# A change to a kernel

A Trainium2 kernel in Tile. Each change is traced through the code before it is run; then its result is given, and at the end why.

## The inputs

The reference program's inputs, by name, type and shape:

~~~text
L0_attn_x: float32 [4, 2048, 512]
L0_attn_ocr_context: float32 [4, 1024, 512]
L0_attn_Wq: float32 [512, 512]
L0_attn_bq: float32 [512]
L0_attn_Wk: float32 [512, 512]
L0_attn_bk: float32 [512]
L0_attn_Wv: float32 [512, 512]
L0_attn_bv: float32 [512]
L0_attn_Wo: float32 [512, 512]
L0_attn_bo: float32 [512]
L0_attn_ocr_bias: float32 [512]
L0_ffn_weight: float32 [512, 512]
L0_ffn_bias: float32 [512]
~~~

## The kernel

This version passes the check below.

~~~python
import math
from collections import deque
from contextlib import ExitStack
import concourse.bass as bass
import concourse.tile as tile
from concourse import mybir
from concourse._compat import with_exitstack
from concourse.masks import make_identity
F32 = mybir.dt.float32
F32R = mybir.dt.float32r
I32 = mybir.dt.int32
F8 = mybir.dt.float8e4
AF = mybir.ActivationFunctionType
ALU = mybir.AluOpType
AX = mybir.AxisListType
PSUM = bass.MemoryType.PSUM
DRAM = bass.MemoryType.DRAM
P = 128
D = 512
KC = D // P
NH = 16
HD = 32
GH = 4
NG = NH // GH
NBK = 512
EPS = 1e-5
SCALE = 1.0 / math.sqrt(HD)
BAND = 2
BAND_VAL = 0.1
LAG = 2
POOL_COLS = 1408
CH = (0, 2)
OFF = 8
PB = 6
WB = dict(x=2, x1=2, kh=2, kl=2, avs=1, qh=2, ql=2, xd=1)
EDGE = dict(x="p", xn="p", x1="ks", xd="qs")
def _band_factors():
    want = float(BAND_VAL) * math.sqrt(HD)
    best = None
    for a in range(2048, 4096):
        b = round(want * 4096 * 4096 / a)
        if 1024 <= b < 4096:
            e = abs(a * b / (4096.0 * 4096.0) - want)
            if best is None or e < best[0]:
                best = (e, a / 4096.0, b / 4096.0)
    return best[1], best[2]
@with_exitstack
def block_kernel(ctx: ExitStack, tc: tile.TileContext, x, wq, wk, wv, wo, wf,
                 bq, bk, ob, bv, bo, bf, out):
    nc = tc.nc
    B, S, _ = x.shape
    NT = S // P
    NQ = S // NBK
    TB = NBK // P
    TOK = 256
    const = ctx.enter_context(tc.tile_pool(name="const", bufs=1))
    wpool = ctx.enter_context(tc.tile_pool(name="wpool", bufs=2))
    kp = ctx.enter_context(tc.tile_pool(name="kp", bufs=4))
    qp = ctx.enter_context(tc.tile_pool(name="qp", bufs=2))
    h4 = ctx.enter_context(tc.tile_pool(name="h4", bufs=1))
    pp = ctx.enter_context(tc.tile_pool(name="pp", bufs=PB))
    accp = ctx.enter_context(tc.tile_pool(name="accp", bufs=2))
    vgp = ctx.enter_context(tc.tile_pool(name="vgp", bufs=4))
    xtp = ctx.enter_context(tc.tile_pool(name="xtp", bufs=2))
    wk2 = ctx.enter_context(tc.tile_pool(name="wk2", bufs=1))
    sm = ctx.enter_context(tc.tile_pool(name="sm", bufs=2))
    dr = ctx.enter_context(tc.tile_pool(name="dr", bufs=2, space=DRAM))
    dr1 = ctx.enter_context(tc.tile_pool(name="dr1", bufs=1, space=DRAM))
    ps_t = ctx.enter_context(tc.tile_pool(name="ps_t", bufs=3, space=PSUM))
    ps_s = ctx.enter_context(tc.tile_pool(name="ps_s", bufs=3, space=PSUM))
    ps_a = ctx.enter_context(tc.tile_pool(name="ps_a", bufs=1, space=PSUM))
    ps_m = ctx.enter_context(tc.tile_pool(name="ps_m", bufs=1, space=PSUM))
    def raw(t):
        return t.bitcast(F32)
    edge = dict(on=True, i=0)
    def big(pool, tag, dt=F32):
        return pool.tile([P, GH, NBK], dt, tag=tag, name=tag)
    def w2k(tag, dt=F32, bufs=None, shape=None):
        where = EDGE.get(tag) if edge["on"] else None
        if where == "p":
            return pp.tile([P, 2, NBK], dt, tag="p", name=tag)[:, 0, :]
        if where:
            return big(kp if where == "ks" else qp, where, dt)[:, 0, :]
        return wk2.tile(shape or [P, D], dt, tag=tag, name=tag, bufs=bufs or WB.get(tag, 1))
    def mbank():
        if edge["on"]:
            edge["i"] += 1
            pool, tag = ((ps_m, "m"), (ps_t, "t"), (ps_t, "t"), (ps_a, "a"), (ps_t, "t"))[edge["i"] % 5]
        else:
            pool, tag = ps_m, "m"
        return pool.tile([P, D], F32, tag=tag, name="mb")
    def mbank3():
        return mbank().rearrange("p (k t) -> p k t", k=KC)
    ident = const.tile([P, P], F32, name="ident")
    make_identity(nc, ident)
    ones = const.tile([P, HD], F32, name="ones")
    nc.gpsimd.memset(ones, 1.0)
    fa, fb = _band_factors()
    bandi = const.tile([P, P], F32R, name="bandi")
    nc.vector.tensor_scalar(bandi, ident, fa, None, op0=ALU.mult)
    BW = P + 2 * BAND
    bandf = wk2.tile([P, BW], F32, tag="rb", name="bandf")
    nc.gpsimd.memset(bandf, fb)
    nc.gpsimd.affine_select(bandf, bandf, pattern=[[1, BW]], base=0, channel_multiplier=-1,
                            compare_op=ALU.is_ge, fill=0.0)
    nc.gpsimd.affine_select(bandf, bandf, pattern=[[-1, BW]], base=2 * BAND, channel_multiplier=1,
                            compare_op=ALU.is_ge, fill=0.0)
    bandb = const.tile([P, BW], F32R, name="bandb")
    nc.vector.tensor_copy(bandb, bandf)
    bqt = const.tile([P, KC], F32, name="bqt")
    bkt = const.tile([P, KC], F32, name="bkt")
    obt = const.tile([P, KC], F32, name="obt")
    nc.sync.dma_start(bqt, bq)
    nc.sync.dma_start(bkt, bk)
    nc.sync.dma_start(obt, ob)
    nc.vector.tensor_add(bqt, bqt, obt)
    bvt = const.tile([P, KC], F32, name="bvt")
    bot = const.tile([P, D], F32, name="bot")
    bft = const.tile([P, D], F32, name="bft")
    nc.scalar.dma_start(bvt, bv)
    nc.scalar.dma_start(bot, bo)
    nc.scalar.dma_start(bft, bf)
    negd = dr1.tile([1, GH * NBK], F32, name="negd")
    negs = wk2.tile([1, GH, P], F32, tag="qh", name="negs", bufs=WB["qh"])
    nc.vector.memset(negs, -1.0)
    for i in range(TB):
        nc.sync.dma_start(negd[:, i * D:(i + 1) * D], negs.rearrange("o h p -> o (h p)"))
    def split(hi, lo, src):
        nc.scalar.copy(hi, src)
        nc.vector.tensor_tensor(lo, src, hi, op=ALU.subtract)
    wd = {}
    def prep_chunk(name, src, k, hi, lo):
        if name not in wd:
            wd[name] = dr1.tile([2, P, KC, D], F32, name=f"w_{name}")
        d = wd[name]
        t = w2k("x")
        nc.sync.dma_start(t, src[k * P:(k + 1) * P, :])
        split(hi, lo, t)
        nc.sync.dma_start(d[0, :, k, :], raw(hi))
        nc.sync.dma_start(d[1, :, k, :], raw(lo))
        return t
    def prep_weight(name, src, W):
        for k in range(KC):
            prep_chunk(name, src, k, W[0][:, k, :], W[1][:, k, :])
    def prep_out():
        ps = [None]
        def one(k):
            if k == 0:
                ps[0] = mbank()
            t = prep_chunk("o", wo, k, w2k("qh", F32R), w2k("ql", F32R))
            rep = w2k("xn", shape=[P, P])
            nc.vector.tensor_copy(rep, bvt[:, k:k + 1].to_broadcast([P, P]))
            nc.tensor.matmul(ps[0], rep, t, start=k == 0, stop=k == KC - 1)
            if k == KC - 1:
                nc.vector.tensor_add(bot, bot, ps[0])
        def both():
            for k in range(KC):
                one(k)
        return [both]
    def new_W():
        t = wpool.tile([P, 2, KC, D], F32R, tag="W", name="W")
        return t[:, 0], t[:, 1]
    def load_weight(name):
        W = new_W()
        for i in range(2):
            nc.sync.dma_start(raw(W[i]), wd[name][i])
        return W
    inv = 64.0 / 7.5
    def tt(o, a, b, op):
        nc.vector.tensor_tensor(o, a, b, op=op)
    def block_max(src):
        amax = sm.tile([P, NH], F32, tag="amax", name="amax")
        nc.vector.tensor_reduce(amax, blk(src), axis=AX.X, op=ALU.max, apply_absolute_value=True)
        return amax
    def residual(d, num, q, s, sh, sl, tmp, qh, ql):
        nc.vector.tensor_copy(qh, q)
        tt(ql, q, qh, ALU.subtract)
        for i, (u, v) in enumerate(((qh, sh), (qh, sl), (ql, sh), (ql, sl))):
            if v is None:
                continue
            if isinstance(v, float):
                nc.vector.tensor_scalar(tmp, u, v, None, op0=ALU.mult)
            else:
                tt(tmp, u, v, ALU.mult)
            tt(d, d if i else num, tmp, ALU.subtract)
    def exact_scale(amax):
        def t16(tag, dt=F32):
            return sm.tile([P, NH], dt, tag=tag, name=tag, bufs=1)
        q = t16("e_q")
        nc.vector.tensor_scalar(q, amax, inv, None, op0=ALU.mult)
        d = t16("e_d")
        residual(d, amax, q, None, 7.5 / 64.0, None, t16("e_t"), t16("e_h", F32R), t16("e_l"))
        s64 = sm.tile([P, NH], F32, tag="s64", name="s64")
        nc.vector.scalar_tensor_tensor(s64, d, inv, q, op0=ALU.mult, op1=ALU.add)
        nc.vector.tensor_scalar_max(s64, s64, 64.0e-30)
        sh = t16("e_sh", F32R)
        nc.vector.tensor_copy(sh, s64)
        sl = t16("e_sl")
        tt(sl, s64, sh, ALU.subtract)
        ri = t16("e_ri")
        nc.vector.reciprocal(ri, s64)
        return s64, sh, sl, ri
    def bc(s64):
        return s64.unsqueeze(2).to_broadcast([P, NH, 32])
    def blk(t):
        return t.rearrange("p (b e) -> p b e", e=32)
    def ffn_weight_steps():
        dd = dr1.tile([2, P, KC, D], F32, name="w_f")
        wd["f"] = dd
        for o in range(KC):
            t = w2k("x")
            nc.sync.dma_start(t, wf[o * P:(o + 1) * P, :])
            sb, sh, sl, ri = exact_scale(block_max(t))
            yield
            tq = w2k("xn")
            d = w2k("x1")
            tt(blk(tq), blk(t), bc(ri), ALU.mult)
            qh = w2k("ah", F32R)
            ql = w2k("al")
            tmp = w2k("xd")
            nc.scalar.copy(qh, tq)
            tt(ql, tq, qh, ALU.subtract)
            yield
            for i, (u, v) in enumerate(((qh, sh), (qh, sl), (ql, sh), (ql, sl))):
                tt(blk(tmp), blk(u), bc(v), ALU.mult)
                tt(d, d if i else t, tmp, ALU.subtract)
                if i % 2:
                    yield
            tt(blk(d), blk(d), bc(ri), ALU.mult)
            tt(tq, tq, d, ALU.add)
            q1 = w2k("q8", F8)
            nc.vector.tensor_copy(q1, tq, saturate=False)
            yield
            tl = w2k("x1")
            nc.vector.tensor_scalar(tl, tq, -(2.0 ** -14), None, op0=ALU.add)
            q2 = w2k("q8b", F8)
            nc.vector.tensor_copy(q2, tl, saturate=False)
            sq = w2k("xd")
            tt(sq, q1, q2, ALU.add)
            tie = w2k("al")
            nc.vector.scalar_tensor_tensor(tie, tq, 2.0, sq, op0=ALU.mult, op1=ALU.is_equal)
            yield
            dq = w2k("ah")
            tt(dq, q2, q1, ALU.subtract)
            tt(dq, dq, tie, ALU.mult)
            tt(dq, dq, q1, ALU.add)
            wdq = w2k("xd")
            tt(blk(wdq), blk(dq), bc(sb), ALU.mult)
            yield
            pt = mbank3()
            for k in range(KC):
                nc.tensor.transpose(pt[:, k, :], wdq[:, k * P:(k + 1) * P], ident)
            hi = w2k("qh", F32R, shape=[P, KC, P])
            lo = w2k("ql", F32R, shape=[P, KC, P])
            split(hi, lo, pt)
            nc.sync.dma_start(dd[0, :, :, o * P:(o + 1) * P], raw(hi))
            nc.sync.dma_start(dd[1, :, :, o * P:(o + 1) * P], raw(lo))
            yield
    def steps(make, count):
        box = []
        def step():
            if not box:
                box.append(make())
            next(box[0], None)
        def last():
            if not box:
                box.append(make())
            for _ in box[0]:
                pass
        return [step] * (count - 1) + [last]
    def whole(gen):
        for _ in gen:
            pass
    def ln_stats(srcs):
        n = len(srcs)
        mv = sm.tile([P, n, nc.vector.BN_AGGR_DIM], F32, tag="mv", name="mv")
        for i, src in enumerate(srcs):
            st = sm.tile([P, nc.vector.BN_STATS_DIM], F32, tag="st", name="st")
            nc.vector.bn_stats(st, src)
            nc.vector.bn_aggr(mv[:, i, :], st)
        return mv
    def ln_rstd(mv):
        n = mv.shape[1]
        ve = sm.tile([P, n], F32, tag="ve", name="ve")
        nc.vector.tensor_scalar_add(ve, mv[:, :, 1], EPS)
        rs = sm.tile([P, n], F32, tag="rstd", name="rstd")
        ri = rs.bitcast(I32)
        nc.vector.tensor_single_scalar(ri, ve.bitcast(I32), 1, op=ALU.logical_shift_right)
        nc.vector.tensor_scalar(ri, ri, -1, 0x5F3759DF, op0=ALU.mult, op1=ALU.add)
        w = sm.tile([P, n], F32, tag="rw", name="rw")
        for _ in range(3):
            tt(w, rs, rs, ALU.mult)
            tt(w, w, ve, ALU.mult)
            nc.vector.tensor_scalar(w, w, -0.5, 1.5, op0=ALU.mult, op1=ALU.add)
            tt(rs, rs, w, ALU.mult)
        return rs
    def ln_apply(dst, src, mv, rs, i):
        nc.vector.tensor_scalar(dst, src, mv[:, i, 0:1], rs[:, i:i + 1], op0=ALU.subtract, op1=ALU.mult)
    PASSES = ((0, 0), (0, 1), (1, 0))
    scr = {}
    def new_batch(b):
        scr[b] = dict(
            q=(dr.tile([D, S], F32, tag="qh", name=f"qh{b}"), dr.tile([D, S], F32, tag="ql", name=f"ql{b}")),
            k=(dr.tile([D, S], F32, tag="kh", name=f"kh{b}"), dr.tile([D, S], F32, tag="kl", name=f"kl{b}")),
            v=dr.tile([S, D], F32, tag="v", name=f"v{b}"),
            ao=(dr.tile([D, S], F32, tag="aoh", name=f"aoh{b}"), dr.tile([D, S], F32, tag="aol", name=f"aol{b}")),
        )
    NTK = S // TOK
    PT = TOK // P
    def new_xT():
        return xtp.tile([P, 2, KC, TOK], F32R, tag="xT", name="xT")
    def token_load(b, n):
        xs = []
        for i in range(PT):
            xt = w2k("x")
            r0 = n * TOK + i * P
            nc.sync.dma_start(xt, x[b, r0:r0 + P, :])
            xs.append(xt)
        return xs
    def token_stats(xs):
        mv = ln_stats(xs)
        return mv, ln_rstd(mv)
    def token_turn(xs, mv, rs, xT):
        for i in range(PT):
            xn = w2k("xn")
            ln_apply(xn, xs[i], mv, rs, i)
            pt = mbank3()
            for k in range(KC):
                nc.tensor.transpose(pt[:, k, :], xn[:, k * P:(k + 1) * P], ident)
            split(xT[:, 0, :, i * P:(i + 1) * P], xT[:, 1, :, i * P:(i + 1) * P], pt)
            if i < PT - 1:
                yield
    def project_qk(b, W, xT, which, n, m):
        s = scr[b][which]
        ps = mbank()[:, :TOK]
        i = 0
        for k in range(KC):
            for (a, c) in PASSES:
                nc.tensor.matmul(ps, W[a][:, k, m * P:(m + 1) * P], xT[:, c, k, :],
                                 start=i == 0, stop=i == 3 * KC - 1)
                i += 1
            if k == 1:
                yield
        bias = (bqt if which == "q" else bkt)[:, m:m + 1]
        hi = w2k("kh", F32R, shape=[P, TOK])
        lo = w2k("kl", F32R, shape=[P, TOK])
        nc.scalar.activation(hi, ps, AF.Identity, bias=bias)
        nc.vector.scalar_tensor_tensor(lo, ps, bias, hi, op0=ALU.add, op1=ALU.subtract)
        cols = slice(n * TOK, (n + 1) * TOK)
        nc.sync.dma_start(s[0][m * P:(m + 1) * P, cols], raw(hi))
        nc.sync.dma_start(s[1][m * P:(m + 1) * P, cols], raw(lo))
    def project_v(b, W, xT, n, i):
        ps = mbank()
        j = 0
        for k in range(KC):
            for (a, c) in PASSES:
                nc.tensor.matmul(ps, xT[:, a, k, i * P:(i + 1) * P], W[c][:, k, :],
                                 start=j == 0, stop=j == 3 * KC - 1)
                j += 1
            if k < KC - 1:
                yield
        v = wk2.tile([P, D], F32, tag="x1", name="v", bufs=WB["x1"])
        nc.scalar.copy(v, ps)
        r0 = n * TOK + i * P
        nc.sync.dma_start(scr[b]["v"][r0:r0 + P, :], v)
    def new_xTd():
        return dr1.tile([NTK, P, 2, KC, TOK], F32, tag="xTd", name="xTd")
    def phase1_tasks(b):
        new_batch(b)
        st = {}
        def begin():
            st["q"] = load_weight("q")
            st["k"] = load_weight("k")
            st["xTd"] = new_xTd()
            st["xs"] = token_load(b, 0)
        def stats(n):
            st["mr"] = token_stats(st["xs"])
        def turn(n):
            st["xT"] = new_xT()
            yield from token_turn(st["xs"], *st["mr"], st["xT"])
            nc.sync.dma_start(st["xTd"][n], raw(st["xT"]))
            if n + 1 < NTK:
                st["xs"] = token_load(b, n + 1)
        def reload(n):
            st["xv", n] = new_xT()
            nc.sync.dma_start(raw(st["xv", n]), st["xTd"][n])
        def vv(n, i):
            if i == 0:
                if n == 0:
                    st["v"] = load_weight("v")
                    reload(0)
                if n + 1 < NTK:
                    reload(n + 1)
            yield from project_v(b, st["v"], st["xv", n], n, i)
        tasks = [begin]
        for n in range(NTK):
            tasks.append(lambda n=n: stats(n))
            tasks += steps(lambda n=n: turn(n), 2)
            for m in range(KC):
                for w in "qk":
                    tasks += steps(lambda n=n, m=m, w=w: project_qk(b, st[w], st["xT"], w, n, m), 2)
        for n in range(NTK):
            for i in range(PT):
                tasks += steps(lambda n=n, i=i: vv(n, i), KC)
        return tasks
    def phase3_tasks(b, ns, st):
        tiles = [t for n in ns for t in range(n * TB, (n + 1) * TB)]
        def load(t):
            xt = w2k("x")
            nc.sync.dma_start(xt, x[b, t * P:(t + 1) * P, :])
            aa = [w2k("ah", F32R, shape=[P, KC, P]), w2k("al", F32R, shape=[P, KC, P])]
            for i in range(2):
                nc.sync.dma_start(raw(aa[i]),
                                  scr[b]["ao"][i][:, t * P:(t + 1) * P].rearrange("(k p) t -> p k t", p=P))
            st["in", t] = xt, aa
        def begin():
            if "o" not in st:
                st["o"] = load_weight("o")
                st["f"] = load_weight("f")
            load(tiles[0])
        def linear(aa, W, ps):
            j = 0
            for k in range(KC):
                for (a, c) in PASSES:
                    nc.tensor.matmul(ps, aa[a][:, k, :], W[c][:, k, :], start=j == 0, stop=j == 3 * KC - 1)
                    j += 1
                if k < KC - 1:
                    yield
        def attn_out(t):
            xt, aa = st.pop(("in", t))
            ps = mbank()
            yield from linear(aa, st["o"], ps)
            if t + 1 in tiles:
                load(t + 1)
            nc.vector.tensor_add(xt, xt, bot)
            x1 = w2k("x1")
            nc.vector.tensor_add(x1, ps, xt)
            st["x1", t] = x1
        def rstd(t):
            mv = ln_stats([st["x1", t - 1], st["x1", t]])
            rs = ln_rstd(mv)
            for i in range(2):
                st["ln", t - 1 + i] = mv, rs, i
        def quant(t):
            x1 = st["x1", t]
            xn = w2k("xn")
            ln_apply(xn, x1, *st.pop(("ln", t)))
            nc.vector.tensor_add(x1, x1, bft)
            sb = sm.tile([P, NH], F32, tag="s64", name="s64")
            nc.vector.tensor_scalar(sb, block_max(xn), inv, 64.0e-30, op0=ALU.mult, op1=ALU.max)
            ri = sm.tile([P, NH], F32, tag="ri", name="ri")
            nc.vector.reciprocal(ri, sb)
            q8 = w2k("q8", F8)
            nc.vector.tensor_tensor(blk(q8), blk(xn), bc(ri), op=ALU.mult, saturate=False)
            xd = w2k("xd")
            nc.vector.tensor_tensor(blk(xd), blk(q8), bc(sb), op=ALU.mult)
            st["xd", t] = xd
        def ffn(t):
            xd = st.pop(("xd", t))
            x1 = st.pop(("x1", t))
            pt = mbank3()
            for k in range(KC):
                nc.tensor.transpose(pt[:, k, :], xd[:, k * P:(k + 1) * P], ident)
            aa = [w2k("qh", F32R, shape=[P, KC, P]), w2k("ql", F32R, shape=[P, KC, P])]
            split(aa[0], aa[1], pt)
            ps = mbank()
            yield
            yield from linear(aa, st["f"], ps)
            nc.vector.tensor_add(x1, ps, x1)
            nc.sync.dma_start(out[b, t * P:(t + 1) * P, :], x1)
        tasks = [begin]
        for t in tiles[::2]:
            tasks += steps(lambda t=t: attn_out(t), KC)
            tasks += steps(lambda t=t: attn_out(t + 1), KC)
            tasks.append(lambda t=t: rstd(t + 1))
            tasks.append(lambda t=t: quant(t))
            tasks.append(lambda t=t: quant(t + 1))
            tasks += steps(lambda t=t: ffn(t), KC + 1)
            tasks += steps(lambda t=t: ffn(t + 1), KC + 1)
        return tasks
    class RowMax:
        UNITS = TB * NQ
        def __init__(self, b, g, n, kmem):
            self.kmem = kmem
            self.b, self.g, self.n = b, g, n
            self.q = h4.tile([P, NBK], F32R, tag="q4", name="q4", bufs=2)
            nc.sync.dma_start(raw(self.q), scr[b]["q"][0][g * P:(g + 1) * P, n * NBK:(n + 1) * NBK])
            self.mx = sm.tile([P, GH, TB, NQ], F32, tag="mx", name="mx")
            self.i = 0
        def kpair(self, j):
            key = (self.b, self.g, j)
            if key not in self.kmem:
                k = h4.tile([P, 2 * NBK], F32R, tag="k4", name="k4", bufs=3)
                nc.sync.dma_start(raw(k), scr[self.b]["k"][0][self.g * P:(self.g + 1) * P,
                                                               2 * j * NBK:(2 * j + 2) * NBK])
                self.kmem[key] = k
            return self.kmem[key]
        def prefetch(self):
            for j in range(NQ // 2):
                self.kpair(j)
        def half(self):
            i = self.i
            self.i += 1
            hp, u = i % 2, i // 2
            j, qt, kp2 = u % 2, (u // 2) % TB, u // (2 * TB)
            k = self.kpair(kp2)
            kc = 2 * kp2 + j
            for hh in (2 * hp, 2 * hp + 1):
                r = slice(HD * hh, HD * hh + HD)
                ps = ps_s.tile([P, NBK], F32, tag="s", name="pss")
                nc.tensor.matmul(ps, self.q[r, qt * P:(qt + 1) * P], k[r, j * NBK:(j + 1) * NBK],
                                 start=True, stop=True)
                o = self.mx[:, hh, qt, kc:kc + 1]
                if hh in CH:
                    if j == 0:
                        if hh == 0:
                            self.cp = w2k("cp", shape=[P, len(CH), NBK], bufs=1)
                        nc.scalar.copy(self.cp[:, CH.index(hh), :], ps)
                    else:
                        c = self.cp[:, CH.index(hh), :]
                        nc.vector.tensor_tensor_scan(c, ps, c, -3.0e38, op0=ALU.max, op1=ALU.max)
                        if hh == CH[-1]:
                            st = CH[1] if len(CH) > 1 else 1
                            nc.vector.tensor_copy(self.mx[:, 0:hh + 1:st, qt, 2 * kp2:2 * kp2 + 2],
                                                  self.cp[:, :, NBK - 1:NBK].to_broadcast([P, len(CH), 2]))
                else:
                    nc.vector.tensor_reduce(o, ps, axis=AX.X, op=ALU.max)
        def finish(self, qs):
            c = sm.tile([P, GH * TB], F32, tag="c", name="c")
            nc.vector.tensor_reduce(c, self.mx.rearrange("p h t k -> p (h t) k"), axis=AX.X, op=ALU.max)
            pt = mbank()[:GH * TB, :P]
            nc.tensor.transpose(pt, c, ident)
            cT = sm.tile([GH * TB, P], F32R, tag="cT", name="cT")
            nc.vector.tensor_copy(cT, pt)
            nc.sync.dma_start(raw(qs)[3 * HD:3 * HD + 1].rearrange("o h (t j) -> o (h t) j", j=P), raw(cT))
    def load_q(b, g, n):
        q = big(qp, "qs", F32R)[:HD * 3 + 1]
        for r, src in enumerate((0, 1, 0)):
            v = scr[b]["q"][src][g * P:(g + 1) * P, n * NBK:(n + 1) * NBK]
            nc.sync.dma_start(raw(q)[r * HD:(r + 1) * HD], v.rearrange("(h d) s -> d h s", d=HD))
        return q
    def load_k(b, g, j):
        k = big(kp, "ks", F32R)[:HD * 3 + 1]
        for r, src in enumerate((0, 0, 1)):
            v = scr[b]["k"][src][g * P:(g + 1) * P, j * NBK:(j + 1) * NBK]
            nc.sync.dma_start(raw(k)[r * HD:(r + 1) * HD], v.rearrange("(h d) s -> d h s", d=HD))
        nc.sync.dma_start(raw(k)[3 * HD:3 * HD + 1].rearrange("o h s -> o (h s)"), negd)
        return k
    def load_v(b, g, j):
        v = vgp.tile([P, TB, P], F32, tag="vg", name="vg")
        nc.sync.dma_start(v, scr[b]["v"][j * NBK:(j + 1) * NBK, g * P:(g + 1) * P].rearrange("(t p) f -> p t f", p=P))
        return v
    def exp_half(qs, ks, n, t, hp, between):
        pt = pp.tile([P, 2, NBK], F32, tag="p", name="p")
        lo_q = t * P - BAND
        a, z = max(lo_q, n * NBK), min(t * P + P + BAND, (n + 1) * NBK)
        kk = slice((t % TB) * P, (t % TB) * P + P)
        for j in range(2):
            ps = ps_t.tile([P, NBK], F32, tag="t", name="pst")
            h = 2 * hp + j
            nc.tensor.matmul(ps, ks[:, h, kk], qs[:, h, :], start=True, stop=z <= a)
            if z > a:
                nc.tensor.matmul(ps[:, a - n * NBK:z - n * NBK], bandi, bandb[:, a - lo_q:z - lo_q],
                                 start=False, stop=True)
            nc.scalar.activation(pt[:, j, :], ps, AF.Exp, scale=SCALE)
            between(h)
        return pt
    new_batch(0)
    W0 = {}
    for w, src in (("k", wk), ("q", wq)):
        W0[w] = new_W()
        prep_weight(w, src, W0[w])
    xTd = new_xTd()
    xTs = []
    for n in range(NTK):
        xs = token_load(0, n)
        mr = token_stats(xs)
        if n < 4:
            xT = big(kp, "ks", F32R)
        elif n < 6:
            xT = big(accp, "acc", F32R)
        if n < 6:
            xT = xT.rearrange("p h s -> p (h s)").rearrange("p (a k t) -> p a k t", a=2, k=KC)
        else:
            xT = new_xT()
        xTs.append(xT)
        whole(token_turn(xs, *mr, xT))
        nc.scalar.dma_start(xTd[n], raw(xT))
        for w in "kq":
            whole(project_qk(0, W0[w], xT, w, n, 0))
        if n == 1:
            W0["v"] = big(qp, "qs", F32R), big(qp, "qs", F32R)
            prep_weight("v", wv, W0["v"])
    def first_rest():
        tasks = []
        st = {}
        def reload(n):
            st[n] = new_xT()
            nc.sync.dma_start(raw(st[n]), xTd[n])
        for n in range(NTK):
            for m in range(1, KC):
                def qk(n=n, m=m):
                    if m == 1:
                        if n == 0:
                            reload(0)
                        if n + 1 < NTK:
                            reload(n + 1)
                    for w in "qk":
                        yield from project_qk(0, W0[w], st[n], w, n, m)
                        yield
                tasks += steps(qk, 4)
        return tasks
    qbs = [(b, g, n) for b in range(B) for g in range(NG) for n in range(NQ)]
    QB = NG * NQ
    UB = QB * NT
    segs = []
    def seg(a, z, make):
        segs.append([4 * a, 4 * z, make, None, 0])
    seg(0, 3 * NT - OFF - 3, first_rest)
    seg(4, 6 * NT, lambda: prep_out() + steps(ffn_weight_steps, 7 * KC))
    for b in range(B):
        o = b * UB
        nxt = b + 1 < B
        if b > 0:
            seg(o + 6, o + (6 * NT if nxt else 12 * NT), lambda b=b: phase3_tasks(b - 1, range(NQ), {}))
        if nxt:
            seg(o + 6 * NT, o + 15 * NT - OFF - 3, lambda b=b: phase1_tasks(b + 1))
    stl = {}
    for n in range(NQ - 1):
        a = (B - 1) * UB + (QB - NQ + 1 + n) * NT + 5
        seg(a, a + NT, lambda n=n: phase3_tasks(B - 1, [n], stl))
    def run_bg(u):
        for sg in segs:
            if u < sg[0] or (sg[3] is not None and sg[4] >= len(sg[3])):
                continue
            if sg[3] is None:
                sg[3] = sg[2]()
            due = len(sg[3]) if u >= sg[1] else -(-len(sg[3]) * (u - sg[0] + 1) // (sg[1] - sg[0]))
            while sg[4] < min(due, len(sg[3])):
                sg[3][sg[4]]()
                sg[4] += 1
    kmem = {}
    ks, vs = {}, {}
    rms = {}
    def get_rm(j):
        if j not in rms and j < len(qbs):
            rms[j] = RowMax(*qbs[j], kmem)
            rms[j].prefetch()
        return rms.get(j)
    rm = get_rm(0)
    get_rm(1)
    vt = [(n, i) for n in range(NTK) for i in range(PT)]
    while rm.i < 2 * RowMax.UNITS:
        rm.half()
        if rm.i % 2 == 0:
            n, i = vt.pop(0)
            whole(project_v(0, W0["v"], xTs[n], n, i))
    edge["on"] = False
    qs = load_q(*qbs[0])
    rm.finish(qs)
    for _ in range(2 * OFF):
        get_rm(1).half()
    for j in range(NQ):
        ks[0, 0, j] = load_k(0, 0, j)
        vs[0, 0, j] = load_v(0, 0, j)
    av_q = deque()
    for i, (b, g, n) in enumerate(qbs):
        nxt = qbs[i + 1] if i + 1 < len(qbs) else None
        nqs = load_q(*nxt) if nxt else None
        av = [None]
        acc = big(accp, "acc")
        first = []
        def make_av(t, halves, v, b=b, g=g, n=n, av=av, acc=acc):
            def f():
                if t == 0:
                    av[0] = ps_a.tile([P, NBK], F32, tag="a", name="pav")
                for h in range(GH):
                    nc.tensor.matmul(av[0][h * HD:(h + 1) * HD, :], v[:, t % TB, h * HD:(h + 1) * HD],
                                     halves[h // 2][:, h % 2, :], start=t == 0, stop=t == NT - 1)
                if t < NT - 1:
                    return
                avs = w2k("avs")
                nc.scalar.copy(avs, av[0])
                ss = mbank()
                for h in range(GH):
                    nc.tensor.matmul(ss[h * HD:(h + 1) * HD, :], ones, acc[:, h, :], start=True, stop=True)
                rb = w2k("rb")
                nc.scalar.copy(rb, ss)
                sd = dr.tile([2, GH, NBK], F32, tag="sd", name="sd")
                for h in range(GH):
                    nc.sync.dma_start(sd[0, h:h + 1, :], rb[h * HD:h * HD + 1, :])
                rc = sm.tile([P, NBK // HD], F32, tag="rc", name="rc")
                nc.sync.dma_start(rc, sd[0].rearrange("h (r c) -> (h r) c", r=HD))
                nc.vector.reciprocal(rc, rc)
                nc.sync.dma_start(sd[1].rearrange("h (r c) -> (h r) c", r=HD), rc)
                for h in range(GH):
                    nc.sync.dma_start(rb[h * HD:(h + 1) * HD, :], sd[1, h:h + 1, :].to_broadcast([HD, NBK]))
                nc.vector.tensor_tensor(avs, avs, rb, op=ALU.mult)
                hi = w2k("qh", F32R)
                lo = w2k("ql", F32R)
                split(hi, lo, avs)
                for pl, tl in enumerate((hi, lo)):
                    nc.sync.dma_start(scr[b]["ao"][pl][g * P:(g + 1) * P, n * NBK:(n + 1) * NBK], raw(tl))
            return f
        for t in range(NT):
            halves = []
            for hp in range(2):
                halves.append(exp_half(qs, ks[b, g, t // TB], n, t, hp, lambda h: run_bg((i * NT + t) * 4 + h)))
                rm = get_rm(i + 1 + (t + OFF) // NT)
                if rm is not None:
                    rm.half()
            if nxt and t == NT - 1 - OFF:
                rms.pop(i + 1).finish(nqs)
            if t == 0:
                first = halves
            else:
                for hp in range(2):
                    src = first[hp].rearrange("p h s -> p (h s)") if t == 1 else \
                        acc[:, 2 * hp:2 * hp + 2, :].rearrange("p h s -> p (h s)")
                    dst = acc[:, 2 * hp:2 * hp + 2, :].rearrange("p h s -> p (h s)")
                    new = halves[hp].rearrange("p h s -> p (h s)")
                    C = min(2 * NBK, max(0, POOL_COLS - 2 * NBK * hp))
                    if C > 0:
                        nc.gpsimd.tensor_add(dst[:, :C], src[:, :C], new[:, :C])
                    if C < 2 * NBK:
                        nc.vector.tensor_add(dst[:, C:], src[:, C:], new[:, C:])
            av_q.append(make_av(t, halves, vs[b, g, t // TB]))
            if len(av_q) > LAG:
                av_q.popleft()()
            if n == NQ - 1 and t % TB == TB - 1 and nxt:
                ks[nxt[0], nxt[1], t // TB] = load_k(nxt[0], nxt[1], t // TB)
                vs[nxt[0], nxt[1], t // TB] = load_v(nxt[0], nxt[1], t // TB)
            if t == NT - OFF - 4:
                get_rm(i + 2)
        qs = nqs
    edge["on"] = True
    while av_q:
        av_q.popleft()()
    for sg in segs:
        run_bg(10 ** 9)
    for f in phase3_tasks(B - 1, [NQ - 1], stl):
        f()
def kernel(**inputs):
    import numpy as np
    import concourse.bacc as bacc
    from concourse.bass_utils import run_bass_kernel_spmd
    def get(n):
        return np.asarray(inputs[n])
    def tr(n):
        return np.ascontiguousarray(get(n).T)
    def col(n):
        return np.ascontiguousarray(get(n).reshape(KC, P).T)
    def rows(n):
        return np.ascontiguousarray(np.broadcast_to(get(n)[None, :], (P, D)))
    arrays = dict(
        x_in=np.ascontiguousarray(get("L0_attn_x")),
        wq_t=tr("L0_attn_Wq"), wk_t=tr("L0_attn_Wk"), wv_t=tr("L0_attn_Wv"), wo_t=tr("L0_attn_Wo"),
        wf_in=np.ascontiguousarray(get("L0_ffn_weight")),
        bq_c=col("L0_attn_bq"), bk_c=col("L0_attn_bk"), ob_c=col("L0_attn_ocr_bias"),
        bv_c=col("L0_attn_bv"), bo_r=rows("L0_attn_bo"), bf_r=rows("L0_ffn_bias"),
    )
    nc = bacc.Bacc("TRN2", target_bir_lowering=False, num_devices=1)
    args = [nc.dram_tensor(n, a.shape, mybir.dt.from_np(a.dtype), kind="ExternalInput").ap()
            for n, a in arrays.items()]
    args.append(nc.dram_tensor("y_out", arrays["x_in"].shape, F32, kind="ExternalOutput").ap())
    with tile.TileContext(nc) as tc:
        block_kernel(tc, *args)
    r = run_bass_kernel_spmd(nc, [arrays], core_ids=[0])
    return r.results[0]["y_out"]
~~~

## The check

Each version is built for the chip and then run in the instruction-level simulator with its race detector on. The run must end, and the outputs must be finite and agree with the reference within bounds. A version can fail by a data race, a semaphore race, a deadlock, NaN or inf, wrong values, a read of memory that it has not written, or a refusal by the build. The simulator fills memory that was never written with NaN and refuses most reads of bytes that still belong to an earlier tile. Tile gives a tile its slot at its first write; tiles of one tag take their slots in the order in which the code first writes them, while other ready work may be reordered; a deadlock over slots is found when the kernel is built.

## Change 1, to the kernel above

~~~diff
--- before.py
+++ after.py
@@ -31,6 +31,7 @@
 POOL_COLS = 1408
 CH = (0, 2)
 OFF = 8
+MAN = (mybir.EngineType.PE,)
 PB = 6
 WB = dict(x=2, x1=2, kh=2, kl=2, avs=1, qh=2, ql=2, xd=1)
 EDGE = dict(x="p", xn="p", x1="ks", xd="qs")
@@ -664,6 +665,9 @@
         ks[0, 0, j] = load_k(0, 0, j)
         vs[0, 0, j] = load_v(0, 0, j)
     av_q = deque()
+    manual = ctx.enter_context(ExitStack())
+    if MAN:
+        manual.enter_context(tc.manual_schedule(engines=set(MAN)))
     for i, (b, g, n) in enumerate(qbs):
         nxt = qbs[i + 1] if i + 1 < len(qbs) else None
         nqs = load_q(*nxt) if nxt else None
@@ -733,6 +737,7 @@
             if t == NT - OFF - 4:
                 get_rm(i + 2)
         qs = nqs
+    manual.close()
     edge["on"] = True
     while av_q:
         av_q.popleft()()
~~~

### Trace

1. The diff has three hunks.
   - Hunk 1 adds `MAN = (mybir.EngineType.PE,)`, a constant.
   - Hunk 2, after `av_q = deque()`, opens `tc.manual_schedule(engines=set(MAN))` around the main `for i, (b, g, n)` loop. It touches only the order of TensorE instructions; no tile, shape, tag, bank or index changes.
   - Hunk 3 adds `manual.close()` after the loop, before `edge["on"] = True`.

2. Hunk 1: the name is new and is read only in hunk 2. It adds no operand and no bytes, so no write-before-read question arises.

3. Hunks 2 and 3, lifetime: `ctx.enter_context(ExitStack())` is closed explicitly and again, harmlessly, at function exit. The body of `manual_schedule` is not printed. Its name and its `engines` argument indicate that PE instructions of the loop keep the order of the code, while the other engines are still scheduled freely. What matters is whether that order can be executed with the given slots.

4. Tag "p", six slots. At t, `av_q` holds t-1 and t-2, which is four tiles, and `exp_half` writes two more: six. The AV matmuls for t-2 follow the exps of t in the code, and the first tile of t+1 comes after them. The order fits PB=6 exactly.

5. Tag "vg", four slots. At t=3 of the last n, `load_v` writes a new tile while the AV of t=2 and t=3 on the old one is still queued. The load is a DMA, not PE work; the PE instructions up to the AV at t=5 do not read the new tile. It waits and then proceeds.

6. Tag "a", one slot. The AV closure of t=NT-1 is popped at the next block's t=1, and the new `av[0]` is first written at t=2. Program order suits it.

7. Tag "m", `ps_m` with `bufs=1`. Inside the loop `edge["on"]` is False, so `mbank()` always takes `ps_m, "m"`. Users are `project_qk`, `prep_out`, `ffn_weight_steps`, `linear`, `rm.finish` and `ss = mbank()`. `project_qk` has `if k == 1: yield`, which leaves its accumulator half filled. Does another user first-write an "m" tile in that gap?

8. Sizes: `n < 4`, `n < 6`, then two `xtp` slots fit NTK=8, so S=2048, NT=16, NQ=4. Segment 0 runs from 0 to 4*(48-11)=148 with 8*3*4=96 tasks. The four steps of `qk` are: q for k=0,1; q for k=2,3 with its evacuation; k for k=0,1; the rest. After an odd number of tasks an "m" bank is open.

9. First trips: due = ceil(96(u+1)/148). u=0 gives 1 (open), u=1 gives 2 (closed). At u=16 due is ceil(11.03)=12, closed, and `prep_out`'s single task runs whole. No collision there.

10. `rms.pop(i + 1).finish(nqs)` runs at t=NT-1-OFF=7 of i=0, after the last `run_bg` of that t, u=31. Due is ceil(96*32/148)=ceil(20.76)=21, odd. An accumulator of `project_qk` is open: its matmuls for k=0,1 are issued, those for k=2,3 come in task 22, at u=32 (ceil(21.4)=22).

11. The PE code order is therefore: qk matmuls k=0,1 into "m"; then `nc.tensor.transpose(pt, c, ident)` into a new "m" tile; then, in t=8, qk matmuls k=2,3. The transpose needs the sole slot. The slot is freed only after `nc.scalar.activation(hi, ps, ...)` and the subtract have read the finished sum, which need the later matmuls. With PE held to code order those cannot pass the transpose: a cycle.

12. Why does the version before live? There the k=2,3 matmuls are ready work and can be moved ahead of the transpose blocked on a slot. The Trainium skill (TensorE page) says MATMULs start and complete in program order, so the chip cannot undo the order either.

13. Other instances: segment 1 covers u=16 to 384 with 29 tasks; its ninth task, the first `mbank3()` of `ffn_weight_steps`, falls due at u=117. Segment 0 then has ceil(76.54)=77 tasks done, odd, so the transposes again land on an open bank. `ss = mbank()` can also fall between yields of `linear`. The hazard is structural.

14. Weighing: pools p, vg and a follow code order without trouble. The one-slot "m" tag does not, and the first cycle is at i=0, t=7, independent of timing on the other engines. No wrong values or races precede it, since slots and dependencies are still tracked. The forecast is a deadlock over slots, found when the kernel is built; the remaining doubt is the unseen body of `manual_schedule`.

Verdict before the run: it deadlocks (chance of passing: 6 in 100).

### Result

The version deadlocked.

~~~text
DeadlockException: Deadlock detected!
Tile W_6456 (needed by I-6457, InstDMACopy from kernel.py::167) is waiting for a slot of tag 'W' (without tag= or offset=, a tile's tag is its name) of pool 'wpool' (bufs=2); all of that tag's slots are held by W_146, W_172.
Tile qs_2604 (needed by I-2605, InstDMACopy from kernel.py::541) is waiting for a slot of tag 'qs' (without tag= or offset=, a tile's tag is its name) of pool 'qp' (bufs=2); all of that tag's slots are held by qs_1396, qs_1541.
Tile ks_4607 (needed by I-4611, InstDMACopy from kernel.py::548) is waiting for a slot of tag 'ks' (without tag= or offset=, a tile's tag is its name) of pool 'kp' (bufs=4); all of that tag's slots are held by ks_1511, ks_1518, ks_1525, ks_1532.
Tile vg_4612 (needed by I-4613, InstDMACopy from kernel.py::552) is waiting for a slot of tag 'vg' (without tag= or offset=, a tile's tag is its name) of pool 'vgp' (bufs=4); all of that tag's slots are held by vg_1516, vg_1523, vg_1530, vg_1537.
Tile xT_2186 (needed by I-2187, InstDMACopy from kernel.py::600) is waiting for a slot of tag 'xT' (without tag= or offset=, a tile's tag is its name) of pool 'xtp' (bufs=2); all of that tag's slots are held by xT_1553, xT_1874.
Tile x_5903 (needed by I-5904, InstDMACopy from kernel.py::213) is waiting for a slot of tag 'x' (without tag= or offset=, a tile's tag is its name) of pool 'wk2' (bufs=2); all of that tag's slots are held by x_3682, x_4832.
Tile q4_4001 (needed by I-4002, InstDMACopy from kernel.py::488) is waiting for a slot of tag 'q4' (without tag= or offset=, a tile's tag is its name) of pool 'h4' (bufs=2); all of that tag's slots are held by q4_1900, q4_2945.
Tile mb_2102 (needed by I-2103, InstMatmult from kernel.py::533) is waiting for a slot of tag 'm' of pool 'ps_m' (bufs=1); all of that tag's slots are held by mb_2083.
[cut]
~~~

## Trying a fix

Step 11's cycle: mb_2102, needed by I-2103 (line 533, the transpose in `finish`), waits on the sole "m" slot held by mb_2083, likely the open `project_qk` accumulator. A second "m" slot, taken from `ps_s`, also covers step 13's users. The message is cut.

~~~diff
--- before.py
+++ after.py
@@ -69,7 +69,7 @@
     dr1 = ctx.enter_context(tc.tile_pool(name="dr1", bufs=1, space=DRAM))
     ps_t = ctx.enter_context(tc.tile_pool(name="ps_t", bufs=3, space=PSUM))
-    ps_s = ctx.enter_context(tc.tile_pool(name="ps_s", bufs=3, space=PSUM))
+    ps_s = ctx.enter_context(tc.tile_pool(name="ps_s", bufs=2, space=PSUM))
     ps_a = ctx.enter_context(tc.tile_pool(name="ps_a", bufs=1, space=PSUM))
-    ps_m = ctx.enter_context(tc.tile_pool(name="ps_m", bufs=1, space=PSUM))
+    ps_m = ctx.enter_context(tc.tile_pool(name="ps_m", bufs=2, space=PSUM))
     def raw(t):
         return t.bitcast(F32)
~~~

In the loop at most one "m" accumulator stays open across yields; every other user empties its bank without later PE work, so two slots suffice in code order. PSUM remains 3+2+1+2=8 banks. Two "s" slots suffice, since each score tile is read at once. The late "vg" loads and the second `xd` wait only on PE work that can proceed. The unseen body of `manual_schedule` is the main remaining risk, so a pass is likely. Chance of passing: 82 in 100.

The patched version passed the check.

The pass confirms that a second "m" slot removes the deadlock while `manual_schedule` still holds TensorE, so the patch cures the fault. It gives up one of three `ps_s` slots, so a score tile now waits while two earlier score tiles, not three, are still unread. The body of `manual_schedule` and the writer of `mb_2083` stay unseen, and the patched version was not run on a chip.

## Why change 1 failed

The rule follows from the slots and the held order: where an engine is held to code order, none of its instructions may wait for a slot whose release needs a later instruction of that engine. In the main loop an accumulation left open across a `yield` and a tile of another user make two, and `bufs=1` gave one. Before the change, the scheduler's freedom to issue the remaining matmuls ahead of a blocked transpose protected these lines.

On a chip. The build stops while the instructions are being ordered, so no program exists and nothing reaches a chip.

On a chip. The build stops while the instructions are being ordered, so no program exists and nothing reaches a chip.

The trace in hindsight. Steps 10 and 11 decided it, and the numbers recount: 20.76 gives 21 and 21.4 gives 22.

Step 7 is false in its list, "Users are `project_qk`, `prep_out`, `ffn_weight_steps`, `linear`, `rm.finish` and `ss = mbank()`": `token_turn`, `project_v`, `attn_out` and `ffn` also call `mbank()` or `mbank3()` inside the loop (the first two only where `B` is more than 1), and `linear` only fills the bank that its caller took.

Step 3 guessed the unseen body of `manual_schedule`; both results agree with that guess. Step 8 inferred S=2048, which is printed in the shape of `L0_attn_x`; the message's four `ks` holders, with the next `ks` tile far later in the numbering, fit NQ=4. Step 13's later collision (u=117, 77 steps) recounts, but the failing build shows only the earlier one; the patched version has slots for both.

To carry over. When a change holds one engine to code order, take each first write to a tag that an instruction of that engine makes or waits for, and count the earlier tiles of the tag whose release still needs a later instruction of that engine. The tag needs at least one slot more than that count; a split accumulation with another user between its halves is the case here.
